# A change to a kernel

A Trainium2 kernel in raw Bass. Each change is traced through the code before it is run; then its result is given, and at the end why.

## The inputs

The reference program's inputs, by name, type and shape:

~~~text
x: float32 [8, 224, 512]
ctx_1024: float32 [8, 750, 512]
mask_BxSxS2_bf0: bool [8, 224, 750]
mask_BxS2_bf0: bool [8, 750]
L0_xattn_Wq: float32 [512, 512]
L0_xattn_bq: float32 [512]
L0_xattn_Wk: float32 [512, 512]
L0_xattn_bk: float32 [512]
L0_xattn_Wv: float32 [512, 512]
L0_xattn_bv: float32 [512]
L0_xattn_Wo: float32 [512, 512]
L0_xattn_bo: float32 [512]
L0_ffn_Wg: float32 [8, 512]
L0_ffn_ln_scale: float32 [8, 512]
L0_ffn_ln_bias: float32 [8, 512]
L0_ffn_W1: float32 [8, 512, 128]
L0_ffn_b1: float32 [8, 128]
L0_ffn_W2: float32 [8, 128, 512]
L0_ffn_b2: float32 [8, 512]
L1_xattn_Wqkv: float32 [512, 1536]
L1_xattn_bqkv: float32 [1536]
L1_xattn_Wqkv_aux: float32 [512, 1536]
L1_xattn_bqkv_aux: float32 [1536]
L1_xattn_Wo: float32 [512, 512]
L1_xattn_bo: float32 [512]
L1_xattn_g: float32 [16]
L1_ffn_w_gate: float32 [1536, 512]
L1_ffn_w_up: float32 [1536, 512]
L1_ffn_w_down: float32 [512, 1536]
~~~

## The kernel

This version passes the check below. Parts that the changes do not touch are left out, as marked.

~~~python
from contextlib import ExitStack
import concourse.bass as bass
from concourse import mybir
F32 = mybir.dt.float32
F32R = mybir.dt.float32r
BF16 = mybir.dt.bfloat16
U8 = mybir.dt.uint8
ALU = mybir.AluOpType
ACT = mybir.ActivationFunctionType
AX = mybir.AxisListType
RMAX = bass.bass_isa.ReduceOp.max
P = 128
B, S, D, S2 = 8, 224, 512, 750
H, DH = 16, 32
HG = P // DH
G = H // HG
C = D // P
T = 112
TB = S // T
NT = B * TB
KC = (S2 + P - 1) // P
SP2 = KC * P
VW = DH + 1
E, HID = 8, 128
FF = 1536
FI = FF // P
EPS = 1e-5
MASKED = -float(2.0 ** 100)
SCALE = float(DH) ** -0.5
def f32(ap):
    return ap.bitcast(F32)
class Phase:
# ... lines 33 to 42 left out
    def sb(self, name, shape, dt=F32):
        return self.stack.enter_context(self.nc.sbuf_tensor(f"{self.name}_{name}", shape, dt))
    def ps(self, name, shape, dt=F32):
        return self.stack.enter_context(self.nc.psum_tensor(f"{self.name}_{name}", shape, dt))
    def sem(self, name, start=0):
        self.semaphores.append(self.nc.alloc_semaphore(f"{self.name}_{name}"))
        if start:
            self.nc.gpsimd.sem_inc(self.semaphores[-1], start)
        return self.semaphores[-1]
    def sems(self, name, n, start=0):
        return [self.sem(f"{name}{i}", start) for i in range(n)]
# ... lines 54 to 56 left out
    def __init__(self, ph, weights, raw_cols=C * D):
        self.src = weights
        self.hi = [ph.sb(f"w{i}h", [P, w.shape[1], w.shape[2]], F32R) for i, w in enumerate(weights)]
        self.lo = [ph.sb(f"w{i}l", [P, w.shape[1], w.shape[2]], F32R) for i, w in enumerate(weights)]
        self.raw = ph.sb("wraw", [P, 2, raw_cols])
        self.loaded = ph.sems("w_loaded", 2)
# ... lines 63 to 81 left out
    def wait(self, pe):
        pe.wait_ge(self.lo_done, len(self.src))
# ... lines 84 to 89 left out
def ctx_projections(nc, ctx_t, weights, bk, bv, k_scr, v_scr):
    HALF = (376, 374)
    PER = 2 * G * 2 + 2 * KC
    BANKS = 8
    with Phase(nc, "cp") as ph:
# ... lines 95 to 97 left out
        kst = [ph.sb(f"kst{i}", [P, 2, S2], F32R) for i in range(G)]
        vst = ph.sb("vst", [P, 4, H, VW])
# ... lines 100 to 105 left out
        passed = ph.sem("passed")
# ... lines 107 to 179 left out
        def _(act):
            w.split_hi(act)
            act.wait_ge(consts, 32)
            with act.Fori(0, B // 2) as i:
                for p in range(2):
                    b = i * 2 + p
                    for l in range(2):
                        for g in range(G):
                            act.wait_ge(k_stored[g], 1 + b * 32 + 16 * l)
                            for half in range(2):
                                n = (l * G + g) * 2 + half
                                lo = half * HALF[0]
# ... lines 192 to 196 left out
        def _(dve):
# ... lines 198 to 203 left out
            with dve.Fori(0, B // 2) as i:
                for p in range(2):
                    b = i * 2 + p
                    for l in range(2):
                        for g in range(G):
                            for half in range(2):
                                n = (l * G + g) * 2 + half
                                lo = half * HALF[0]
# ... lines 212 to 226 left out
class LayerNormStats:
    def __init__(self, ph, twice=False):
# ... lines 229 to 264 left out
    def on_pool(self, pool):
# ... lines 266 to 269 left out
        first = t[9] if self.twice else self.rstd[:, :]
# ... lines 271 to 283 left out
def batch_pairs(engine, body):
    with engine.Fori(0, B // 2 - 1) as i:
        for p in range(2):
            body(i * 2 + p, p, False)
    for p in range(2):
        body(B - 2 + p, p, p == 1)
class TransposedTokens:
# ... lines 291 to 295 left out
        self.ident = ph.sb("ident", [P, P])
        self.ident_done = ph.sem("ident_done")
        self.xn_ready, self.xt_ready = ph.sem("xn_ready"), ph.sem("xt_ready")
        self.hi, self.lo = ph.sem("xt_hi"), ph.sem("xt_lo", start=1)
# ... lines 300 to 306 left out
    def pe_transpose(self, pe, b, p):
        pe.wait_ge(self.xn_ready, b * TB + TB)
        pe.wait_ge(self.lo, 1 + b)
        for t in range(TB):
            for c in range(C):
                last = pe.transpose(self.ps[:, c // 2, c % 2 * S + t * T:c % 2 * S + (t + 1) * T],
# ... lines 313 to 321 left out
def token_projections(nc, name, x, x_src, weights, bq, bv, q_scr, v_scr):
    NP = 1 if len(weights) == 1 else 2
    with_v = len(weights) == 3
    PER = NP * G + (TB if with_v else 0)
    BANKS = 4
    with Phase(nc, name) as ph:
# ... lines 328 to 331 left out
        vst = ph.sb("vst", [T, TB, H, VW])
# ... lines 333 to 370 left out
        def _(pe):
            pe.wait_ge(tt.ident_done, 2)
            tt.pe_transpose(pe, 0, 0)
            w.wait(pe)
            def body(b, p, last):
                if not last:
                    tt.pe_transpose(pe, b + 1, 1 - p)
                pe.wait_ge(tt.lo, 1 + b + 1)
                n = 0
                for i in range(NP):
                    for g in range(G):
                        pe.wait_ge(bank_free, b * PER + (n + 1))
                        three_passes(pe, ps[:, (p * PER + n) % BANKS, 0:S],
                                     lambda a, c: (w.hi[i], w.lo[i])[a][:, c, g * P:(g + 1) * P],
                                     lambda a, c: tt.xt[p][a][:, c, :]).then_inc(tile_ready, 1)
                        n += 1
                for t in range(TB if with_v else 0):
                    pe.wait_ge(bank_free, b * PER + (n + 1))
                    three_passes(pe, ps[0:T, (p * PER + n) % BANKS, :],
                                 lambda a, c: tt.xt[p][a][:, c, t * T:(t + 1) * T],
                                 lambda a, c: (w.hi[2], w.lo[2])[a][:, c, :]).then_inc(tile_ready, 1)
                    n += 1
            batch_pairs(pe, body)
        @block.scalar
        def _(act):
# ... lines 396 to 398 left out
            def body(b, p, last):
                if not last:
                    act.wait_ge(tile_ready, 1 + b * PER)
                    tt.act_hi(act, b + 1, 1 - p)
                for n in range(NP * G):
                    act.wait_ge(stored[n % G], 1 + b * 16 * NP + 16 * (n // G))
                    act.wait_ge(tile_ready, 1 + b * PER + (n + 1))
                    act.activation(stage[n % G][:, 0, :], ps[:, (p * PER + n) % BANKS, 0:S], ACT.Identity,
                                   bias=bq_sb[:, n // G, n % G:n % G + 1]).then_inc(hi_done, 1)
            batch_pairs(act, body)
        @block.vector
        def _(dve):
            dve.memset(vst[:, :, :, :], 1.0).then_inc(ones, 1)
            dve.memset(credit[:, 0:1], 0.0).then_inc(bank_free, BANKS)
            if x_src is not None:
# ... lines 414 to 420 left out
            def body(b, p, last):
                if not last:
                    dve.wait_ge(tile_ready, 1 + b * PER)
                    tt.dve_normalise(dve, x, b + 1, 1 - p)
                    tt.dve_lo(dve, b + 1, 1 - p)
                for n in range(NP * G):
                    dve.wait_ge(hi_done, b * NP * G + (n + 1))
                    dve.scalar_tensor_tensor(stage[n % G][:, 1, :], ps[:, (p * PER + n) % BANKS, 0:S],
                                             bq_sb[:, n // G, n % G:n % G + 1], f32(stage[n % G][:, 0, :]),
                                             ALU.add, ALU.subtract).then_inc(bank_free, 1)
                for t in range(TB if with_v else 0):
                    n = NP * G + t
                    dve.wait_ge(v_stored[t], 1 + b * 16)
                    dve.wait_ge(tile_ready, 1 + b * PER + (n + 1))
                    dve.tensor_tensor(vst[:, t, :, 0:DH],
                                      ps[0:T, (p * PER + n) % BANKS, :].rearrange("p (h d) -> p h d", h=H),
                                      bv_sb[0:T, :].rearrange("p (h d) -> p h d", h=H),
                                      ALU.add).then_inc(bank_free, 1)
# ... lines 439 to 460 stand in the diff
        bo_sb = ph.sb("bo", [T, D])
        credit = ph.sb("credit", [P, 4])
        slot = ph.ps("slot", [P, 2, 1024])
        st_ps = ph.ps("st_ps", [P, 3, 512])
# ... lines 465 to 476 stand in the diff
            mbt = [ph.sb(f"mbt{i}", [P, KC, S], BF16) for i in range(2)]
            m_raw, mt_raw = ph.sb("m_raw", [T, TB, S2], U8), ph.sb("mt_raw", [P, KC, S], U8)
            kp_raw, kpt_raw = ph.sb("kp_raw", [T, S2], U8), ph.sb("kpt_raw", [P, KC], U8)
            kpb, kptb = ph.sb("kpb", [T, S2], BF16), ph.sb("kptb", [P, KC])
            mask_loaded, mask_conv = ph.sem("mask_loaded"), ph.sem("mask_conv", start=1)
        if gates is not None:
            gate_raw, gate = ph.sb("gate_raw", [T, H]), [ph.sb(f"gate{i}", [T, H]) for i in range(3)]
# ... lines 484 to 489 stand in the diff
        def _(sp):
            w.load(sp)
            sp.dma_start(bo_sb[:, :], bo).then_inc(consts, 16)
            if gates is not None:
                sp.dma_start(gate_raw[:, :], gates).then_inc(consts, 16)
            sp.wait_ge(init, INIT)
            sp.wait_ge(ident_done, 3 + G)
            def body(b, p, last):
                if masks:
                    sp.wait_ge(mask_conv, 1 + b * NM)
                    sp.sem_inc(passed, 1)
                    attn_mask, attn_mask_t, key_mask, key_mask_t = masks
                    full = KC - 1
                    sp.dma_start(m_raw[:, :, :], attn_mask[bass.ds(b, 1)].rearrange(
                        "b (t p) k -> p (b t) k", p=T)).then_inc(mask_loaded, 16)
                    sp.dma_start(mt_raw[:, 0:full, :], attn_mask_t[bass.ds(b, 1), 0:full * P, :].rearrange(
                        "b (c p) s -> p (b c) s", p=P)).then_inc(mask_loaded, 16)
                    sp.dma_start(mt_raw[0:S2 - full * P, full, :], attn_mask_t[
                        bass.ds(b, 1), full * P:S2, :].rearrange("b p s -> p (b s)")).then_inc(mask_loaded, 16)
                    sp.dma_start(kp_raw[:, :], key_mask[bass.ds(b, 1), :].to_broadcast([T, S2])).then_inc(
                        mask_loaded, 16)
                    sp.dma_start(kpt_raw[:, :], key_mask_t[:, bass.ds(b, 1), :].rearrange(
                        "p b c -> p (b c)")).then_inc(mask_loaded, 16)
                for ui, (src, g) in enumerate(units):
                    keys, k_of, v_of = sources[src]
                    full = (keys - 1) // P
                    sp.wait_ge(pv_done, b * NU * HG + HG * (ui + 1))
# ... lines 517 to 530 stand in the diff
        def _(pool):
# ... lines 532 to 677 stand in the diff
            dve.memset(credit[:, 1:2], 0.0).then_inc(pv_done, CREDIT)
            for g in range(G):
                for lo, hi in pads:
                    dve.memset(f32(kst[g][0:96, :, lo:hi]), 0.0).then_inc(init, 1)
            if masks:
                dve.memset(mt_raw[:, :, :].rearrange("p c s -> p (c s)"), 1).then_inc(init, 1)
            if gates is not None:
                dve.wait_ge(gate_done, 1)
                dve.tensor_scalar(gate[1][:, :], gate[0][:, :], 1.0, None, ALU.add).then_inc(gate_done, 1)
                dve.wait_ge(gate_done, 2)
                dve.reciprocal(gate[0][:, :], gate[1][:, :]).then_inc(gate_done, 1)
                dve.wait_ge(gate_done, 3)
                dve.tensor_scalar(gate[2][:, :], gate[0][:, :], -1.0, 1.0, ALU.mult, ALU.add).then_inc(gate_done, 1)
                dve.wait_ge(gate_done, 4)
            w.split_lo(dve)
            dve.wait_ge(consts, 16 * (2 if gates is not None else 1))
# ... lines 694 to 768 stand in the diff
        tt = TransposedTokens(ph, ln)
        w1_raw = ph.sb("w1_raw", [P, 2, C, HID])
        w1_sc = ph.sb("w1_sc", [P, 2, C, HID])
        w1h, w1l = [ph.sb(f"w1{x_}", [P, E, C, HID], F32R) for x_ in "hl"]
        w2_raw = ph.sb("w2_raw", [P, 2, D])
        w2h, w2l = [ph.sb(f"w2{x_}", [P, E, D], F32R) for x_ in "hl"]
        wg_sb, sc_sb, bi_sb = ph.sb("wg", [P, C, E]), ph.sb("sc", [P, C, E]), ph.sb("bi", [P, C, E])
# ... lines 776 to 783 left out
        hot_t = ph.sb("hot_t", [E, S])
        hid = [ph.sb(f"hid{i}", [P, S]) for i in range(2)]
        hm = [ph.sb(f"hm{i}", [P, S]) for i in range(2)]
        hh = [[ph.sb(f"h{x_}{p}", [P, E, S], F32R) for x_ in "hl"] for p in range(2)]
# ... lines 788 to 792 left out
        w1_loaded, w2_loaded = ph.sems("w1_loaded", 2), ph.sems("w2_loaded", 2)
# ... lines 794 to 804 left out
        def _(sp):
            for dst, src in ((wg_sb[:, :, :], wg), (sc_sb[:, :, :], ln_scale), (bi_sb[:, :, :], ln_bias),
                             (b1_sb[:, :], b1), (b2_sb[:, :], b2)):
                sp.dma_start(dst, src).then_inc(consts, 16)
# ... lines 809 to 816 left out
        def _(pool):
            identity(pool, tt.ident, tt.ident_done)
# ... lines 819 to 821 left out
            pool.affine_select(out=sel[:, :, :], in_=sel[:, :, :], compare_op=ALU.not_equal, fill=1.0, base=0,
# ... lines 823 to 827 left out
        def _(pe):
            pe.wait_ge(tt.ident_done, 2)
            pe.wait_ge(consts, 80)
            for e in range(E):
                pe.wait_ge(w1_loaded[e % 2], 16 * (e // 2 + 1))
                for c in range(C):
                    mm = pe.matmul(small[:, e:e + 1], w1_raw[:, e % 2, c, :], bi_sb[:, c, e:e + 1],
                                   start=c == 0, stop=c == C - 1)
                mm.then_inc(bias_ready, 1)
            tt.pe_transpose(pe, 0, 0)
            def body(b, p, last):
# ... lines 839 to 844 left out
                for t in range(TB):
                    mm = three_passes(pe, small[0:T, t * E:(t + 1) * E],
# ... lines 847 to 858 left out
                for t in range(TB):
                    mm = pe.transpose(small[0:E, 64 + t * T:64 + (t + 1) * T], hot[:, t, :], tt.ident[0:T, 0:T])
# ... lines 861 to 871 left out
                for e in range(E):
                    pe.wait_ge(h_lo, b * E + (e + 1))
                    for t in range(TB):
                        for a, w in ((0, w2h), (0, w2l), (1, w2h)):
                            mm = pe.matmul(y_ps[0:T, t, :], hh[p][a][:, e, t * T:(t + 1) * T], w[:, e, :],
# ... lines 877 to 880 left out
        def _(act):
# ... lines 882 to 891 left out
            def body(b, p, last):
                if not last:
                    act.wait_ge(y_ready, 1 + b)
                    tt.act_hi(act, b + 1, 1 - p)
                for e in range(E):
                    act.wait_ge(hid_ready, b * E + (e + 1))
                    if e >= 2:
                        act.wait_ge(h_masked, 1 + b * E + (e - 1))
                    else:
                        act.wait_ge(h_masked, 1 + b * E)
                    act.activation(hid[e % 2][:, :], hid_ps[e % 2][:, 0:S], ACT.Gelu,
                                   bias=b1f[:, e:e + 1]).then_inc(gelu_done, 1)
            batch_pairs(act, body)
        @block.vector
        def _(dve):
# ... lines 907 to 927 left out
            def body(b, p, last):
# ... lines 929 to 932 left out
                done = 0
                def link(ins):
                    nonlocal done
                    ins.then_inc(gate_step, 1)
                    done += 1
                    dve.wait_ge(gate_step, b * STEPS + done)
# ... lines 939 to 960 left out
                xb = x[:, bass.ds(b * TB, TB), :]
# ... lines 962 to 968 left out
def quantised_input(nc, x, x_scr, xq_hi, xq_lo, sx):
    with Phase(nc, "fq") as ph:
# ... lines 971 to 974 left out
        ident = ph.sb("ident", [P, P])
        ps = ph.ps("ps", [P, 2, 512])
        ident_done, norm, amax, scale = ph.sem("ident_done"), ph.sem("norm"), ph.sem("amax"), ph.sem("scale")
# ... lines 978 to 1045 left out
        self.lo = [ph.sb(f"w_lo{i}", [P, C, P], F32R) for i in range(2)]
        self.ps = ph.ps("w_ps", [P, C, P])
        self.loaded = ph.sems("w_loaded", 2)
        self.step = ph.sem("w_step")
# ... lines 1050 to 1058 left out
        done = 0
        def link(ins):
            nonlocal done
            ins.then_inc(self.step, 1)
            done += 1
            dve.wait_ge(self.step, n * self.STEPS + done)
# ... lines 1065 to 1075 left out
    def transpose(self, pe, n, ident):
        pe.wait_ge(self.step, n * self.STEPS + self.STEPS)
        pe.wait_ge(self.lo_done, 1 + n)
        for c in range(C):
            mm = pe.transpose(self.ps[:, c, :], self.deq[:, c * P:(c + 1) * P], ident[:, :])
        mm.then_inc(self.turned, 1)
# ... lines 1082 to 1088 left out
def up_and_gate(nc, w_up, w_gate, w_down, xq_hi, xq_lo, sx, gate, umax, gmax, up_scr, down_scr):
    NTOK = B * S
# ... lines 1091 to 1095 left out
        ident = ph.sb("ident", [P, P])
# ... lines 1097 to 1205 left out
def activation_and_down(nc, x_scr, up_scr, down_scr, gate, umax, gmax, sx, out):
    NTOK = B * S
# ... lines 1208 to 1223 left out
        passed = ph.sem("passed")
# ... lines 1225 to 1298 left out
            def link(ins):
                ins.then_inc(st, 1)
                count[0] += 1
                dve.wait_ge(st, count[0])
# ... lines 1303 to 1388 left out
def quantised_ffn(nc, x_stack, x, w_up, w_gate, w_down, x_scr, up_scr, down_scr, out):
    NTOK = B * S
# ... lines 1391 to 1397 left out
            gate = x_stack.enter_context(nc.sbuf_tensor("gate", [P, FI, NTOK], F32, side="right"))
# ... lines 1399 to 1437 left out
    keys = a["ctx_1024"].shape[1]
# ... lines 1439 to 1474 left out
~~~

## The check

Each version is built for the chip and then run in the instruction-level simulator with its race detector on. The run must end, and the outputs must be finite and agree with the reference within bounds. A version can fail by a data race, a semaphore race, a deadlock, NaN or inf, wrong values, a read of memory that it has not written, or a refusal by the build. The simulator fills memory that was never written with NaN and refuses most reads of bytes that still belong to an earlier tile. The race detector takes semaphore waits and drains, with what follows from them, as order. Queue order serves between TensorE's matmuls and transposes, except in the row-tile case below; on another engine it does not order a compute instruction's write after an earlier compute instruction's read, whatever the distance. It also counts as data races, when nothing orders them, two engines on one PSUM bank and 32-partition quadrant, reads included; two matmuls from different row tiles of one tiling mode into one bank and quadrant; and two Pool instructions in which different Q7 cores both read or both write the same 16 partitions, the cores being counted from each operand's start partition. A wait on an engine's compute instruction covers its earlier compute instructions. Most reads of SBUF or PSUM bytes last written under another tensor's name are refused, padding included.

## Change 1, to the kernel above

~~~diff
--- before.py
+++ after.py
@@ -439,22 +439,24 @@
             batch_pairs(dve, body)
 def attention(nc, name, x, q_scr, sources, wo, bo, masks=None, gates=None):
     NSRC = len(sources)
-    units = [(src, g) for src in range(NSRC) for g in range(G)]
+    units = [(src, g) for g in range(G) for src in range(NSRC)]
     NU = len(units)
-    SLOTS = (2 * HG + 1) * NU + 2
-    FIRST = 2 * HG + 1
+    NBUF = 4
+    UNIT_SLOTS = 2 * HG + 1
+    SLOTS = UNIT_SLOTS * NU + 2
+    FIRST = 2 * UNIT_SLOTS - 1
     LOADS = 8
     NM = 2 + TB + KC
     with Phase(nc, name) as ph:
         w = SplitWeights(ph, [wo])
-        kst = [ph.sb(f"kst{g}", [97, HG, SP2], F32R) for g in range(G)]
-        qst = [ph.sb(f"qst{g}", [97, HG, S], F32R) for g in range(G)]
-        vst = [ph.sb(f"vst{g}", [P, KC, HG * VW]) for g in range(G)]
+        kst = [ph.sb(f"kst{i}", [97, HG, SP2], F32R) for i in range(NBUF)]
+        qst = [ph.sb(f"qst{i}", [97, HG, S], F32R) for i in range(NBUF)]
+        vst = [ph.sb(f"vst{i}", [P, KC, HG * VW]) for i in range(NBUF)]
         prob = [ph.sb(f"prob{i}", [P, KC, S]) for i in range(2)]
         osb = ph.sb("osb", [T, TB, D])
         part = ph.sb("part", [T, TB, HG, DH])
         ot = [ph.sb(f"ot{x}", [P, C, S], F32R) for x in "hl"]
-        mx = [ph.sb(f"mx{i}", [T, 2 * HG]) for i in range(2)]
+        mx = [ph.sb(f"mx{i}", [T, 2 * HG]) for i in range(NBUF)]
         mrow = [ph.sb(f"mrow{i}", [2 * HG, T], F32R) for i in range(2)]
         rden = [ph.sb(f"rden{i}", [T, TB, HG]) for i in range(3)]
         ident, ident_b = ph.sb("ident", [P, P]), ph.sb("ident_b", [P, P], BF16)
@@ -465,12 +467,12 @@
         o_ps = ph.ps("o_ps", [P, 512])
         o_heads = o_ps[0:T, 0:TB * HG * VW].rearrange("p (t h w) -> p t h w", t=TB, h=HG)
         ident_done, consts, init = ph.sem("ident_done"), ph.sem("consts"), ph.sem("init")
-        loaded = ph.sems("loaded", G)
+        loaded = ph.sems("loaded", NBUF)
         slot_ready, slot_free = ph.sem("slot_ready"), ph.sem("slot_free")
         passed = ph.sem("passed")
         m_stored = ph.sems("m_stored", 2)
         st_ready, exp_done, pv_done = ph.sem("st_ready"), ph.sem("exp_done", start=1), ph.sem("pv_done")
-        o_free, step = ph.sem("o_free", start=1), ph.sem("step")
+        o_free, step_done = ph.sem("o_free", start=1), ph.sem("step_done")
         ot_hi, x_biased = ph.sem("ot_hi"), ph.sem("x_biased")
         if masks:
             mb = [ph.sb(f"mb{i}", [T, TB, S2], BF16) for i in range(2)]
@@ -484,6 +486,34 @@
             gate_done = ph.sem("gate_done")
         CREDIT = 4 * HG
         pads = [(keys, -(-keys // P) * P) for keys, _, _ in sources]
+        PER_BUF = NU // NBUF
+        def slot_of(ui, item, h=0, t=0):
+            at = FIRST + ui * UNIT_SLOTS + (2 if ui else 0)
+            if item == "T":
+                return at
+            if item == "A":
+                return at + 1 + 4
+            if item == "B":
+                return at + 1 + 6 + 1
+            return at + 1 + 2 * h + t + ((h >= 2) + (h >= 3) if ui == 0 else 0)
+        def last_slot(item):
+            return slot_of(NU - 2, "T") + (1 if item == "A" else 2)
+        def ahead(b, p, ui, d, last):
+            if ui + d < NU:
+                return b, p, ui + d
+            return None if last else (b + 1, 1 - p, ui + d - NU)
+        def steps(engine, step, tail):
+            step(0, 0, 0, False, True)
+            def body(b, p, last):
+                for ui in range(1, NU):
+                    step(b, p, ui, last, False)
+                if last:
+                    tail(b, p)
+                else:
+                    step(b + 1, 1 - p, 0, False, False)
+            batch_pairs(engine, body)
+        CONVERT = [(NU - 3, h) for h in range(HG)] + [(NU - 2, 0), (NU - 2, 1)]
+        LINKS = [1 + (2 if masks else 0) + (1 if gates is not None else 0) + (src > 0) for src, g in units]
         INIT = G * len(pads) + (1 if masks else 0)
         block = ph.block()
         @block.sync
@@ -517,14 +547,15 @@
                     kh = [k_of(b, part)[g * P:(g + 1) * P, :].rearrange("(h d) k -> d h k", h=HG) for part in (0, 1)]
                     qh = [q_scr[part, g * P:(g + 1) * P, bass.ds(b * S, S)].rearrange("(h d) s -> d h s", h=HG)
                           for part in (0, 1)]
+                    buf = ui % NBUF
                     for row, part in enumerate((0, 1, 0)):
-                        sp.dma_start(f32(kst[g][row * DH:(row + 1) * DH, :, 0:keys]), kh[part]).then_inc(loaded[g], 16)
+                        sp.dma_start(f32(kst[buf][row * DH:(row + 1) * DH, :, 0:keys]), kh[part]).then_inc(loaded[buf], 16)
                     for row, part in enumerate((0, 0, 1)):
-                        sp.dma_start(f32(qst[g][row * DH:(row + 1) * DH, :, :]), qh[part]).then_inc(loaded[g], 16)
+                        sp.dma_start(f32(qst[buf][row * DH:(row + 1) * DH, :, :]), qh[part]).then_inc(loaded[buf], 16)
                     v = v_of(b)[:, g * HG * VW:(g + 1) * HG * VW]
-                    sp.dma_start(vst[g][:, 0:full, :], v[0:full * P, :].rearrange(
-                        "(c p) w -> p c w", p=P)).then_inc(loaded[g], 16)
-                    sp.dma_start(vst[g][0:keys - full * P, full, :], v[full * P:keys, :]).then_inc(loaded[g], 16)
+                    sp.dma_start(vst[buf][:, 0:full, :], v[0:full * P, :].rearrange(
+                        "(c p) w -> p c w", p=P)).then_inc(loaded[buf], 16)
+                    sp.dma_start(vst[buf][0:keys - full * P, full, :], v[full * P:keys, :]).then_inc(loaded[buf], 16)
             with sp.Fori(0, B) as b:
                 body(b, 0, False)
         @block.gpsimd
@@ -532,146 +563,148 @@
             identity(pool, ident, ident_done)
             pool.wait_ge(ident_done, 2)
             pool.tensor_copy(ident_b[:, :], ident[:, :]).then_inc(ident_done, 1)
-            for g in range(G):
+            for g in range(NBUF):
                 pool.wait_ge(ident_done, 3 + g)
                 pool.memset(f32(kst[g][96:97, :, :]), 1.0).then_inc(ident_done, 1)
-            def m_rows(b, ui):
-                if isinstance(b, int) and b == 0 and ui == 0:
-                    pool.wait_ge(slot_free, 2 + FIRST)
-                    pool.sem_inc(passed, 1)
-                elif ui == 0:
-                    pool.wait_ge(slot_free, b * SLOTS + (2 + FIRST - 2))
-                    pool.sem_inc(passed, 1)
-                else:
-                    pool.wait_ge(slot_free, b * SLOTS + (2 + FIRST + ui * (2 * HG + 1)))
-                    pool.sem_inc(passed, 1)
-                g = units[ui][1]
-                pool.dma_start(f32(qst[g][96:97, :, :]).rearrange("a h (t s) -> a (h t) s", t=TB),
+            def m_rows(b, ui, number):
+                pool.wait_ge(slot_free, number + 3)
+                pool.sem_inc(passed, 1)
+                pool.dma_start(f32(qst[ui % NBUF][96:97, :, :]).rearrange("a h (t s) -> a (h t) s", t=TB),
                                f32(mrow[ui % 2][:, :])).then_inc(m_stored[ui % 2], 16)
-            m_rows(0, 0)
-            def body(b, p, last):
-                for ui in range(1, NU):
-                    m_rows(b, ui)
-                if not last:
-                    m_rows(b + 1, 0)
-            batch_pairs(pool, body)
+            m_rows(0, 0, 2 * HG)
+            def step(b, p, ui, last, first):
+                if (nxt := ahead(b, p, ui, 1, last)):
+                    m_rows(nxt[0], nxt[2], b * SLOTS + slot_of(ui, "T"))
+            steps(pool, step, lambda b, p: None)
         @block.tensor
         def _(pe):
             pe.wait_ge(ident_done, 3)
-            def slot_number(b, ui, j):
-                return b * SLOTS + (ui * (2 * HG + 1) + j)
-            def parity(p, n):
-                return (p * SLOTS + n) % 2
-            def score_tile(b, p, ui, h, t, base, psb):
-                src, g = units[ui]
-                keys = sources[src][0]
-                s = 2 * h + t
-                pe.wait_ge(slot_free, base + (s + 1))
-                par = (psb + s) % 2
-                for lo in range(0, keys, 512):
-                    n = min(512, keys - lo)
-                    last = pe.matmul(slot[0:T, par, lo:lo + n], qst[g][0:96, h, t * T:(t + 1) * T],
-                                     kst[g][0:96, h, lo:lo + n], start=True, stop=not masks)
+            def score_tiles(b, p, ui, h, n0, more=0):
+                keys, k, q = sources[units[ui][0]][0], kst[ui % NBUF], qst[ui % NBUF]
+                for t in range(TB):
+                    pe.wait_ge(slot_free, n0 + (t + 1))
+                    par = (parity0 + t) % 2
+                    for lo in range(0, keys, 512):
+                        n = min(512, keys - lo)
+                        last = pe.matmul(slot[0:T, par, lo:lo + n], q[0:96, h, t * T:(t + 1) * T],
+                                         k[0:96, h, lo:lo + n], start=True, stop=not masks)
+                        if masks:
+                            last = pe.matmul(slot[0:T, par, lo:lo + n], ident_b[0:T, 0:T],
+                                             mb[p][:, t, lo:lo + n], start=False, stop=True)
+                    last.then_inc(slot_ready, 1 + (more if t == TB - 1 else 0))
+            def transpose_maxima(ui, number, par):
+                pe.wait_ge(slot_free, number + 1)
+                pe.transpose(slot[0:2 * HG, par, 0:T], mx[ui % NBUF][:, :], ident[0:T, 0:T]).then_inc(slot_ready, 1)
+            def unit_loaded(b, ui):
+                pe.wait_ge(loaded[ui % NBUF], b * (16 * LOADS * PER_BUF) + 16 * LOADS * (ui // NBUF + 1))
+            def transposed_scores(b, p, ui, h):
+                keys, k, q = sources[units[ui][0]][0], kst[ui % NBUF], qst[ui % NBUF]
+                nch = (keys + P - 1) // P
+                at = 0
+                if nch > 2 or h == 0:
+                    pe.wait_ge(exp_done, b * NU * HG + (1 + ui * HG + h))
+                elif h == 3:
+                    pe.wait_ge(exp_done, b * NU * HG + (1 + ui * HG + 1))
+                if nch <= 2:
+                    at = h % 3
+                for c in range(nch):
+                    out = st_ps[:, at + c // 2, c % 2 * S:c % 2 * S + S]
+                    mm = pe.matmul(out, k[:, h, c * P:(c + 1) * P], q[:, h, :], start=True, stop=not masks)
                     if masks:
-                        last = pe.matmul(slot[0:T, par, lo:lo + n], ident_b[0:T, 0:T],
-                                         mb[p][:, t, lo:lo + n], start=False, stop=True)
-                last.then_inc(slot_ready, 1)
-            def max_transpose(ui, base, psb):
-                pe.wait_ge(slot_free, base + (2 * HG + 2))
-                par = (psb + 2 * HG) % 2
-                pe.transpose(slot[0:2 * HG, par, 0:T], mx[ui % 2][:, :], ident[0:T, 0:T]).then_inc(slot_ready, 1)
-            def phase1_ready(b, ui):
-                src, g = units[ui]
-                pe.wait_ge(loaded[g], b * (16 * LOADS * NSRC) + 16 * LOADS * (src + 1))
-                if masks and ui == 0:
-                    pe.wait_ge(mask_conv, 1 + b * NM + NM)
-            phase1_ready(0, 0)
-            for h in range(HG):
+                        mm = pe.matmul(out, ident_b[:, :], mbt[p][:, c, :], start=False, stop=True)
+                mm.then_inc(st_ready, 1)
+            def probabilities_times_v(n, ui, h):
+                keys, v = sources[units[ui][0]][0], vst[ui % NBUF]
+                nch = (keys + P - 1) // P
+                pe.wait_ge(exp_done, n + 1)
                 for t in range(TB):
-                    score_tile(0, 0, 0, h, t, 0, 0)
-            max_transpose(0, 0, 0)
-            def body(b, p, last):
-                for ui, (src, g) in enumerate(units):
-                    keys = sources[src][0]
-                    nch = (keys + P - 1) // P
-                    follows = not (last and ui == NU - 1)
-                    nb, np_, nu = (b, p, ui + 1) if ui + 1 < NU else (b + 1, 1 - p, 0)
-                    base = b * SLOTS + (FIRST + ui * FIRST)
-                    psb = p * SLOTS + FIRST + ui * FIRST
-                    def probabilities_times_v(h):
-                        k = ui * HG + h
-                        pe.wait_ge(exp_done, 1 + b * NU * HG + (k + 1))
-                        if h == 0:
-                            pe.wait_ge(o_free, 1 + b * NU + ui)
-                        for t in range(TB):
-                            for c in range(nch):
-                                m = min(P, keys - c * P)
-                                last_mm = pe.matmul(o_heads[:, t, h, :], prob[h % 2][0:m, c, t * T:(t + 1) * T],
-                                                    vst[g][0:m, c, h * VW:(h + 1) * VW],
-                                                    start=c == 0, stop=c == nch - 1)
-                        last_mm.then_inc(pv_done, 1)
-                    if follows:
-                        phase1_ready(nb, nu)
-                    pe.wait_ge(m_stored[ui % 2], b * (8 * NU) + 16 * (ui // 2 + 1))
-                    for h in range(HG):
-                        if h == HG - 1 and follows:
-                            max_transpose(nu, base, psb)
-                        pe.wait_ge(exp_done, 1 + b * NU * HG + (ui * HG + h))
-                        for c in range(nch):
-                            out = st_ps[:, c // 2, c % 2 * S:c % 2 * S + S]
-                            last_mm = pe.matmul(out, kst[g][:, h, c * P:(c + 1) * P], qst[g][:, h, :],
-                                                start=True, stop=not masks)
-                            if masks:
-                                last_mm = pe.matmul(out, ident_b[:, :], mbt[p][:, c, :], start=False, stop=True)
-                        last_mm.then_inc(st_ready, 1)
-                        if h >= 1:
-                            probabilities_times_v(h - 1)
-                        if follows:
-                            for nh in ((0, 1), (2,), (3,), ())[h]:
-                                for t in range(TB):
-                                    score_tile(nb, np_, nu, nh, t, base, psb)
-                    probabilities_times_v(HG - 1)
-                base = b * SLOTS + (FIRST + NU * FIRST) - (FIRST if last else 0)
-                psb = p * SLOTS + FIRST + NU * FIRST - (FIRST if last else 0)
-                pe.wait_ge(o_free, 1 + b * NU + NU)
-                pe.wait_ge(slot_free, base + 1)
-                par = psb % 2
+                    for c in range(nch):
+                        m = min(P, keys - c * P)
+                        mm = pe.matmul(o_heads[:, t, h, :], prob[h % 2][0:m, c, t * T:(t + 1) * T],
+                                       v[0:m, c, h * VW:(h + 1) * VW], start=c == 0, stop=c == nch - 1)
+                mm.then_inc(pv_done, 1)
+            def outputs_transposed(number, par):
+                pe.wait_ge(slot_free, number + 1)
                 for t in range(TB):
                     for c in range(C):
                         at = c // 2 * 512 + c % 2 * S + t * T
                         tr = pe.transpose(slot[:, par, at:at + T], osb[:, t, c * P:(c + 1) * P], ident[0:T, 0:T])
                 tr.then_inc(slot_ready, 1)
-                w.wait(pe)
-                pe.wait_ge(slot_free, base + 3)
-                par = (psb + 1) % 2
+            def outputs_times_wo(number, par):
+                pe.wait_ge(slot_free, number + 1)
                 for t in range(TB):
                     mm = three_passes(pe, slot[0:T, par, t * D:(t + 1) * D],
                                       lambda a, c: ot[a][:, c, t * T:(t + 1) * T],
                                       lambda a, c: (w.hi[0], w.lo[0])[a][:, c, :])
                 mm.then_inc(slot_ready, 1)
-            batch_pairs(pe, body)
+            unit_loaded(0, 0)
+            if masks:
+                pe.wait_ge(mask_conv, 1 + NM)
+            parity0 = 0
+            for h in range(HG):
+                score_tiles(0, 0, 0, h, 2 * h)
+            transpose_maxima(0, 2 * HG, 0)
+            unit_loaded(0, 1)
+            parity0 = 1
+            for h in range(HG):
+                score_tiles(0, 0, 1, h, 2 * HG + 1 + 2 * h)
+            w.wait(pe)
+            def step(b, p, ui, last, first):
+                nonlocal parity0
+                nxt, nxt2 = ahead(b, p, ui, 1, last), ahead(b, p, ui, 2, last)
+                if nxt2:
+                    unit_loaded(nxt2[0], nxt2[2])
+                    if masks and nxt2[2] == 0:
+                        pe.wait_ge(mask_conv, nxt2[0] * NM + (NM + 1))
+                pe.wait_ge(m_stored[ui % 2], b * (8 * NU) + 16 * (ui // 2 + 1))
+                for h in range(HG):
+                    k = b * NU * HG + (ui * HG + h)
+                    transposed_scores(b, p, ui, h)
+                    if h == 0 and nxt:
+                        n = slot_of(ui, "T")
+                        transpose_maxima(nxt[2], b * SLOTS + n, n % 2)
+                    if not (first and h == 0):
+                        if h == 1 and not first:
+                            pe.wait_ge(o_free, b * NU + (ui + 1))
+                        probabilities_times_v(k, (ui - (h == 0)) % NU, (h - 1) % HG)
+                    if nxt2:
+                        n = slot_of(ui, "tile", h)
+                        parity0 = n % 2
+                        score_tiles(*nxt2, h, b * SLOTS + n, 1 if first and h in (1, 2) else 0)
+                    if ui == 0 and not first:
+                        if h == 1:
+                            outputs_transposed(b * SLOTS + slot_of(0, "A"), slot_of(0, "A") % 2)
+                        if h == 2:
+                            outputs_times_wo(b * SLOTS + slot_of(0, "B"), slot_of(0, "B") % 2)
+            def tail(b, p):
+                probabilities_times_v(B * NU * HG, NU - 1, HG - 1)
+                pe.wait_ge(o_free, 1 + B * NU)
+                outputs_transposed(b * SLOTS + last_slot("A"), last_slot("A") % 2)
+                outputs_times_wo(b * SLOTS + last_slot("B"), last_slot("B") % 2)
+            steps(pe, step, tail)
         @block.scalar
         def _(act):
             if gates is not None:
                 act.wait_ge(consts, 32)
                 act.activation(gate[0][:, :], gate_raw[:, :], ACT.Exp, scale=-1.0).then_inc(gate_done, 1)
             w.split_hi(act)
-            def body(b, p, last):
-                for ui, (src, g) in enumerate(units):
-                    nch = (sources[src][0] + P - 1) // P
-                    for h in range(HG):
-                        k = ui * HG + h
-                        act.wait_ge(st_ready, b * NU * HG + (k + 1))
-                        act.wait_ge(pv_done, b * NU * HG + (k + CREDIT - 1))
-                        act.activation(prob[h % 2][:, 0:nch, :].rearrange("p (a c) s -> p a (c s)", c=2),
-                                       st_ps[:, 0:nch // 2, 0:2 * S], ACT.Exp, scale=SCALE).then_inc(exp_done, 1)
-                base = b * SLOTS + (FIRST + NU * FIRST) - (FIRST if last else 0)
-                par = (p * SLOTS + FIRST + NU * FIRST - (FIRST if last else 0)) % 2
-                act.wait_ge(slot_ready, base + 1)
+            def outputs_hi(n, par):
+                act.wait_ge(slot_ready, n + 1)
                 act.activation(ot[0][:, :, :].rearrange("p (a c) s -> p a (c s)", a=2),
                                slot[:, par, :].rearrange("p (a n) -> p a n", a=2)[:, :, 0:2 * S],
                                ACT.Identity).then_inc(ot_hi, 1)
-            batch_pairs(act, body)
+            def step(b, p, ui, last, first):
+                nch = (sources[units[ui][0]][0] + P - 1) // P
+                for h in range(HG):
+                    k = ui * HG + h
+                    at = h % 3 if nch <= 2 else 0
+                    act.wait_ge(st_ready, b * NU * HG + (k + 1))
+                    act.wait_ge(pv_done, b * NU * HG + (k + CREDIT - 1))
+                    act.activation(prob[h % 2][:, 0:nch, :].rearrange("p (a c) s -> p a (c s)", c=2),
+                                   st_ps[:, at:at + nch // 2, 0:2 * S], ACT.Exp, scale=SCALE).then_inc(exp_done, 1)
+                    if ui == 0 and h == 1 and not first:
+                        outputs_hi(b * SLOTS + slot_of(0, "A"), slot_of(0, "A") % 2)
+            steps(act, step, lambda b, p: outputs_hi(b * SLOTS + last_slot("A"), last_slot("A") % 2))
         @block.vector
         def _(dve):
             dve.memset(credit[:, 0:1], 0.0).then_inc(slot_free, 2)
@@ -694,75 +727,100 @@
             with dve.Fori(0, NT) as n:
                 xt = x[:, bass.ds(n, 1), :].rearrange("p a d -> p (a d)")
                 dve.tensor_tensor(xt, xt, bo_sb[:, :], ALU.add).then_inc(x_biased, 1)
-            def convert_masks(b, p):
-                dve.wait_ge(mask_loaded, b * 80 + 80)
-                dve.tensor_scalar(kpb[:, :], kp_raw[:, :], MASKED, None, ALU.mult).then_inc(mask_conv, 1)
-                dve.tensor_scalar(kptb[:, :], kpt_raw[:, :], MASKED, None, ALU.mult).then_inc(mask_conv, 1)
-                dve.wait_ge(mask_conv, 1 + b * NM + 2)
+            def convert_masks(b, p, part):
+                if part == 0:
+                    dve.wait_ge(mask_loaded, b * 80 + 80)
+                    dve.tensor_scalar(kpb[:, :], kp_raw[:, :], MASKED, None, ALU.mult).then_inc(mask_conv, 1)
+                    dve.tensor_scalar(kptb[:, :], kpt_raw[:, :], MASKED, None, ALU.mult).then_inc(mask_conv, 1)
+                elif part <= TB:
+                    if part == 1:
+                        dve.wait_ge(mask_conv, b * NM + 3)
+                    dve.scalar_tensor_tensor(mb[p][:, part - 1, :], m_raw[:, part - 1, :], MASKED, kpb[:, :],
+                                             ALU.mult, ALU.add).then_inc(mask_conv, 1)
+                else:
+                    for c in range((part - 1 - TB) * 2, (part - TB) * 2):
+                        dve.tensor_scalar(mbt[p][:, c, :], mt_raw[:, c, :], MASKED, kptb[:, c:c + 1],
+                                          ALU.mult, ALU.add).then_inc(mask_conv, 1)
+            def maxima(ui, h, n0, par0, more=0):
+                keys = sources[units[ui][0]][0]
                 for t in range(TB):
-                    dve.scalar_tensor_tensor(mb[p][:, t, :], m_raw[:, t, :], MASKED, kpb[:, :],
-                                             ALU.mult, ALU.add).then_inc(mask_conv, 1)
-                for c in range(KC):
-                    dve.tensor_scalar(mbt[p][:, c, :], mt_raw[:, c, :], MASKED, kptb[:, c:c + 1],
-                                      ALU.mult, ALU.add).then_inc(mask_conv, 1)
-            def maxima(ui, base, psb):
-                keys = sources[units[ui][0]][0]
-                for s in range(2 * HG):
-                    dve.wait_ge(slot_ready, base + (s + 1))
-                    dve.tensor_reduce(mx[ui % 2][:, s:s + 1], slot[0:T, (psb + s) % 2, 0:keys], AX.X, ALU.max,
-                                      negate=True).then_inc(slot_free, 1)
-                dve.wait_ge(slot_ready, base + (2 * HG + 1))
-                dve.tensor_copy(mrow[ui % 2][:, :], slot[0:2 * HG, (psb + 2 * HG) % 2, 0:T]).then_inc(slot_free, 1)
-            if masks:
-                convert_masks(0, 0)
-            maxima(0, 0, 0)
-            def body(b, p, last):
-                NSTEP = NU * (3 if masks else 2) + sum(1 for s, g in units if s > 0)
-                done = 0
-                for ui, (src, g) in enumerate(units):
-                    if masks and ui == 1 and not last:
-                        convert_masks(b + 1, 1 - p)
-                    nu = (ui + 1) % NU
-                    if not (last and ui == NU - 1):
-                        maxima(nu, b * SLOTS + (FIRST + ui * FIRST), p * SLOTS + FIRST + ui * FIRST)
-                    def link(ins):
-                        nonlocal done
-                        ins.then_inc(step, 1)
-                        done += 1
-                        dve.wait_ge(step, b * NSTEP + done)
-                    dve.wait_ge(pv_done, b * NU * HG + (CREDIT + HG * (ui + 1)))
-                    link(dve.reciprocal(rden[0][:, :, :], o_heads[:, :, :, DH]))
-                    scale = rden[0]
-                    if masks:
-                        link(dve.tensor_scalar(rden[1][:, :, :], mx[ui % 2][:, :].rearrange("p (h t) -> p t h", t=TB),
-                                               -MASKED / 2, None, ALU.is_lt))
-                        link(dve.tensor_tensor(rden[2][:, :, :], rden[0][:, :, :], rden[1][:, :, :], ALU.mult))
-                        scale = rden[2]
-                    if gates is not None:
-                        gs = gate[2 if src == 0 else 0][:, g * HG:(g + 1) * HG].unsqueeze(1).to_broadcast([T, TB, HG])
-                        link(dve.tensor_tensor(rden[2][:, :, :], rden[0][:, :, :], gs, ALU.mult))
-                        scale = rden[2]
-                    scale = scale[:, :, :].unsqueeze(3).to_broadcast([T, TB, HG, DH])
-                    dst = osb[:, :, g * P:(g + 1) * P].rearrange("p t (h d) -> p t h d", h=HG)
-                    if src == 0:
-                        dve.tensor_tensor(dst, o_heads[:, :, :, 0:DH], scale, ALU.mult).then_inc(o_free, 1)
-                    else:
-                        dve.tensor_tensor(part[:, :, :, :], o_heads[:, :, :, 0:DH], scale, ALU.mult).then_inc(step, 1)
-                        done += 1
-                        dve.wait_ge(step, b * NSTEP + done)
-                        dve.tensor_tensor(dst, dst, part[:, :, :, :], ALU.add).then_inc(o_free, 1)
-                base = b * SLOTS + (FIRST + NU * FIRST) - (FIRST if last else 0)
-                psb = p * SLOTS + FIRST + NU * FIRST - (FIRST if last else 0)
-                dve.wait_ge(ot_hi, b + 1)
+                    dve.wait_ge(slot_ready, n0 + (t + 1))
+                    dve.tensor_reduce(mx[ui % NBUF][:, h * TB + t:h * TB + t + 1], slot[0:T, (par0 + t) % 2, 0:keys],
+                                      AX.X, ALU.max, negate=True).then_inc(slot_free, 1 + (more if t == TB - 1 else 0))
+            def maxima_to_row(ui, number, par):
+                dve.wait_ge(slot_ready, number + 1)
+                dve.tensor_copy(mrow[ui % 2][:, :], slot[0:2 * HG, par, 0:T]).then_inc(slot_free, 1)
+            def finalise(b, ui):
+                src, g = units[ui]
+                done = sum(LINKS[:ui])
+                def link(ins):
+                    nonlocal done
+                    ins.then_inc(step_done, 1)
+                    done += 1
+                    dve.wait_ge(step_done, b * sum(LINKS) + done)
+                dve.wait_ge(pv_done, b * NU * HG + (CREDIT + HG * (ui + 1)))
+                link(dve.reciprocal(rden[0][:, :, :], o_heads[:, :, :, DH]))
+                scale = rden[0]
+                if masks:
+                    link(dve.tensor_scalar(rden[1][:, :, :], mx[ui % NBUF][:, :].rearrange("p (h t) -> p t h", t=TB),
+                                           -MASKED / 2, None, ALU.is_lt))
+                    link(dve.tensor_tensor(rden[2][:, :, :], rden[0][:, :, :], rden[1][:, :, :], ALU.mult))
+                    scale = rden[2]
+                if gates is not None:
+                    gs = gate[2 if src == 0 else 0][:, g * HG:(g + 1) * HG].unsqueeze(1).to_broadcast([T, TB, HG])
+                    link(dve.tensor_tensor(rden[2][:, :, :], rden[0][:, :, :], gs, ALU.mult))
+                    scale = rden[2]
+                scale = scale[:, :, :].unsqueeze(3).to_broadcast([T, TB, HG, DH])
+                dst = osb[:, :, g * P:(g + 1) * P].rearrange("p t (h d) -> p t h d", h=HG)
+                if src == 0:
+                    dve.tensor_tensor(dst, o_heads[:, :, :, 0:DH], scale, ALU.mult).then_inc(o_free, 1)
+                else:
+                    link(dve.tensor_tensor(part[:, :, :, :], o_heads[:, :, :, 0:DH], scale, ALU.mult))
+                    dve.tensor_tensor(dst, dst, part[:, :, :, :], ALU.add).then_inc(o_free, 1)
+            def outputs_lo(n, par, passed_batches):
+                dve.wait_ge(ot_hi, passed_batches)
                 dve.tensor_tensor(ot[1][:, :, :].rearrange("p (a c) s -> p a (c s)", a=2),
-                                  slot[:, psb % 2, :].rearrange("p (a n) -> p a n", a=2)[:, :, 0:2 * S],
+                                  slot[:, par, :].rearrange("p (a n) -> p a n", a=2)[:, :, 0:2 * S],
                                   f32(ot[0][:, :, :]).rearrange("p (a c) s -> p a (c s)", a=2),
                                   ALU.subtract).then_inc(slot_free, 1)
-                dve.wait_ge(slot_ready, base + 2)
+            def add_outputs(number, par, b):
+                dve.wait_ge(slot_ready, number + 1)
                 xb = x[:, bass.ds(b * TB, TB), :]
-                dve.tensor_tensor(xb, slot[0:T, (psb + 1) % 2, :].rearrange("p (t d) -> p t d", t=TB), xb,
+                dve.tensor_tensor(xb, slot[0:T, par, :].rearrange("p (t d) -> p t d", t=TB), xb,
                                   ALU.add).then_inc(slot_free, 1)
-            batch_pairs(dve, body)
+            if masks:
+                for part_ in range(6):
+                    convert_masks(0, 0, part_)
+            for h in range(HG):
+                maxima(0, h, 2 * h, 0)
+            maxima_to_row(0, 2 * HG, 0)
+            for h in range(HG):
+                maxima(1, h, 2 * HG + 1 + 2 * h, 1)
+            def step(b, p, ui, last, first):
+                nxt, nxt2 = ahead(b, p, ui, 1, last), ahead(b, p, ui, 2, last)
+                if nxt:
+                    n = slot_of(ui, "T")
+                    maxima_to_row(nxt[2], b * SLOTS + n, n % 2)
+                if ui:
+                    finalise(b, ui - 1)
+                elif not first:
+                    finalise(b - 1, NU - 1)
+                for h in range(HG):
+                    if nxt2:
+                        n = slot_of(ui, "tile", h)
+                        maxima(nxt2[2], h, b * SLOTS + n, n % 2, 1 if first and h in (1, 2) else 0)
+                    if masks and not last and (ui, h) in CONVERT:
+                        convert_masks(b + 1, 1 - p, CONVERT.index((ui, h)))
+                    if ui == 0 and not first:
+                        if h == 1:
+                            outputs_lo(b * SLOTS + slot_of(0, "A"), slot_of(0, "A") % 2, b)
+                        if h == 2:
+                            add_outputs(b * SLOTS + slot_of(0, "B"), slot_of(0, "B") % 2, b - 1)
+            def tail(b, p):
+                finalise(b, NU - 1)
+                outputs_lo(b * SLOTS + last_slot("A"), last_slot("A") % 2, B)
+                add_outputs(b * SLOTS + last_slot("B"), last_slot("B") % 2, b)
+            steps(dve, step, tail)
 def experts(nc, x, wg, ln_scale, ln_bias, w1, b1, w2, b2):
     with Phase(nc, "ex") as ph:
         ln = LayerNormStats(ph, twice=True)
~~~

### Trace

1. The diff in order.
 - Constants: `units` becomes group-major. `NBUF = 4`, `UNIT_SLOTS = 9`, `SLOTS = 9*NU + 2`, `FIRST = 17`.
 - Buffers: `kst`, `qst`, `vst` are indexed by `ui % NBUF`; `mx` grows from two to four tiles.
 - Semaphores: `loaded` is per buffer, and `step` becomes `step_done`.
 - New helpers: `slot_of`, `last_slot`, `ahead`, `steps`, `CONVERT`, `LINKS`.
 - SP: loads go to `buf`.
 - Pool: `m_rows` takes a slot number and waits `number + 3`.
 - PE: rebuilt to score two units ahead; touches `slot` banks, `st_ps`, `o_ps`, `mx`, `ot`, `slot_free`, `slot_ready`, `mask_conv`.
 - ACT: uses rotating `st_ps` regions and a delayed `outputs_hi`.
 - DVE: masks are converted in six parts, maxima are two units ahead, and finalise and output addition are delayed.

2. Slot numbering. The prologue uses 0..7 for unit 0, 8 for its transpose, and 9..16 for unit 1, so `FIRST = 17` fits. Step 0 has T = 17, tiles 18, 19, 20, 21, A = 22, tiles 23, 24, B = 25, tiles 26, 27. Step 1 has T = 17 + 9 + 2 = 28. NU is a multiple of 4, so SLOTS is 38 for NU = 4 or 74 for NU = 8. Both are even, so parity without b is right. The numbering closes.

3. Skipped A and B in the first step. `more` is 1 for h = 1 and 2. Tile 21 raises `slot_ready` by 2 and its reduce raises `slot_free` by 2, giving 2 + 22 + 1 = 25. Tile 23 waits for 24; before slot 21 is freed the count is 23. So bank 1 is free before reuse. Tile 24 needs 25, and bank 0's slot 20 is free by then. Tile 26 needs 27: freeing 23 gives 26 and freeing 24 gives 28. This closes by count.

4. Loads. SP waits `pv_done >= b*NU*HG + HG*(ui+1)` against a credit of 16. For ui = 4 that is 20, or four products, which is unit 0 complete. Reuse of buffer 0 is therefore after its last product. For two sources the source is `ui % 2`, and buffer `ui % 4` always holds one source, so its zeroed pads past `keys` stay zero. `PER_BUF` loads of 128 per batch match `unit_loaded`. Closed.

5. What does `slot_free` mean for data other than the slot itself? DVE gives `slot_free` 2 through `credit`. Each consumer adds 1. A wait for n + 1 therefore means n - 1 consumers finished, namely slots 0..n-2. That is right for reusing one of two banks. It does not cover slot n-1.

6. `transpose_maxima` reads all eight columns: `pe.transpose(slot[0:2 * HG, par, 0:T], mx[ui % NBUF][:, :], ...)` after `pe.wait_ge(slot_free, number + 1)`. The prologue calls it with number 8, so the wait is for 9 and slots 0..6 are reduced. Column 7 is written by the reduce of slot 7, `mx[0][:, 7:8]`, whose increment brings `slot_free` to 10. The removed code waited `base + (2 * HG + 2)`, which is 10 for base 0. The new wait is one short.

7. Could another wait cover column 7? Between score tile 7 and the transpose PE has only its wait for 9. Tile 7 itself waits for 8. The earlier `unit_loaded(0, 0)` and the mask wait precede all maxima. A matmul of slot 7 on PE precedes the DVE reduce, not the reverse. Nothing orders the write of `mx[0][:, 7:8]` before the PE read. PE can start as soon as reduce 6 ends, while reduce 7 still runs or is not started. This is an SBUF read-write race between VectorE and TensorE. The Trainium skill's architecture page states that engines run in parallel and synchronise only through semaphores.

8. Does it persist in the steady steps? Step 0 has T = 17 and waits for 18, so slots 0..15 are freed. Slot 16 writes `mx[1]` column 7. PE's `m_stored[0]` wait follows only slot 8, and the `exp_done` wait is met here by its start value and in later steps comes from ACT, which follows `st_ready`. Neither includes reduce 16. The same gap is present at every T.

9. Output transposes and product. In an ordinary step 0, B = at + 8 waits for at + 9, so slots up to at + 6 are freed, including A = at + 5, whose consumer wrote `ot[1]`. That closes. In the tail B = T + 2 and A = T + 1. The wait B + 1 covers slots up to B - 2 = T, not A. `three_passes` then reads `ot`, which ACT and DVE write for A. The removed code waited `base + 3` for slot `base + 1`, one more. This is a second race, at the end of the phase.

10. Pool: `m_rows` waits number + 3, which is slots 0..number, so the `mrow` copy has landed. For number 8 that is 11, as in the removed `2 + FIRST` with FIRST 9. It closes.

11. Mask conversion. NM = 10. At step NU-2, `ahead(..., 2, ...)` gives unit 0 of batch b+1, so PE first waits `mask_conv >= nxt2[0]*NM + 11`, 21 for b = 0. `CONVERT` puts parts 0..3 in step NU-3: two, one, one and two increments, reaching 11 + 6 = 17. Parts 4 and 5 are at `(NU - 2, 0)` and `(NU - 2, 1)`. Before them DVE runs `maxima_to_row` for T of step NU-2, waiting on a `slot_ready` that PE gives only after its mask wait. PE needs 21 while DVE holds 17: a cycle of waits in any call with `masks`. The call sites are left out. It is reached in step NU-2 of batch 0, after the prologue's transpose.

12. `st_ps` regions. With nch <= 2, h = 0, 1, 2 use regions 0, 1, 2. The h = 0 wait is for all earlier exponentials, and h = 3 waits `exp_done` through h = 0 before reusing region 0. With nch 6 every h waits for the previous exponential. Closed. In `o_ps`, the next unit's first product at h = 1 waits `o_free >= b*NU + ui + 1`, which is 1 plus the finalised earlier units. Closed.

13. Weighing. Three faults: the one-short wait on `mx`, certain by happens-before at the first transpose of any attention phase; the mask cycle, later in a masked phase; and the tail's `ot` race, last. The first is met earliest. The unwritten column may also carry NaN, but the unordered read and write of `mx[0][:, 7:8]` comes at that same access. The forecast is a data race there, with the deadlock as the main alternative report.

Verdict before the run: it fails with a data race (chance of passing: 2 in 100).

### Result

The version failed with a data race.

~~~text
RaceCondition: Single-core race (core 0)
WRITE(a0_mx0) without proper synchronization with prior op READ(a0_mx0) which is PE instruction #3169, but this WRITE is only synchronized with PE instructions through #3168.
Prior Instruction I-2867 :  PE Matmult wait:S[a0_slot_free]>=9 out=[dt.float32@a0_slot_set:[[2048, 8], [1, 112]]] in=[dt.float32@a0_ident_set:[[128, 112], [1, 112]], dt.float32@a0_mx0_set:[[8, 112], [1, 8]]] start_tensor_calc=True stop_tensor_calc=True is_transpose=True tile_size=(128, 32) tile_position=(0, 0)  update:S[a0_slot_ready]++1
Current Instruction I-6062 : DVE TensorReduce wait:S[a0_slot_ready]>=8 out=[dt.float32@a0_mx0_set+7:[[8, 112], [1, 1]]] in=[dt.float32@a0_slot_set+1024:[[2048, 112], [1, 750]]] op=AluOpType.max axis=AxisListType.X negate=True  update:S[a0_slot_free]++1
~~~

## Trying a fix

Steps 6 and 7 found this: the PE transpose with `slot_free` >= 9 reads all of `a0_mx0`, while the DVE reduce with `slot_ready` >= 8 writes column `+7`. The repair needs a wait of number + 2. Steps 9 and 11 name two later faults, mended too: the tail's `ot` wait and the mask cycle.

~~~diff
--- before.py
+++ after.py
@@ -594,5 +594,5 @@
                     last.then_inc(slot_ready, 1 + (more if t == TB - 1 else 0))
             def transpose_maxima(ui, number, par):
-                pe.wait_ge(slot_free, number + 1)
+                pe.wait_ge(slot_free, number + 2)
                 pe.transpose(slot[0:2 * HG, par, 0:T], mx[ui % NBUF][:, :], ident[0:T, 0:T]).then_inc(slot_ready, 1)
             def unit_loaded(b, ui):
@@ -632,5 +632,5 @@
                 tr.then_inc(slot_ready, 1)
             def outputs_times_wo(number, par):
-                pe.wait_ge(slot_free, number + 1)
+                pe.wait_ge(slot_free, number + 2)
                 for t in range(TB):
                     mm = three_passes(pe, slot[0:T, par, t * D:(t + 1) * D],
@@ -656,5 +656,7 @@
                     unit_loaded(nxt2[0], nxt2[2])
                     if masks and nxt2[2] == 0:
-                        pe.wait_ge(mask_conv, nxt2[0] * NM + (NM + 1))
+                        pe.wait_ge(mask_conv, nxt2[0] * NM + (TB + 3))
+                if masks and ui == 0 and not first:
+                    pe.wait_ge(mask_conv, b * NM + (NM + 1))
                 pe.wait_ge(m_stored[ui % 2], b * (8 * NU) + 16 * (ui // 2 + 1))
                 for h in range(HG):
~~~

Number + 2 counts the reduce of slot number - 1, which DVE issues before it waits for the transpose, so no cycle arises. The same count covers A in the tail. With masks, TB + 3 is 5: the initial 1, two key conversions and two `mb` rows, all in step NU - 3. The full count is awaited in step 0, before `mbt` is read. The main risk is another hidden fault in a later phase, or in lines left out. Chance of passing: 85 in 100.

The patched version passed the check.

The run confirms that the patched version passes; it was not run on a chip. The patch cures the race on `mx`, and its other hunks mend the tail's `ot` wait and the mask cycle, though no run tested a hunk alone. In an ordinary step 0, `number + 2` in `outputs_times_wo` orders more than needed: it adds the reduce of slot B - 1, a score tile, and gives up that overlap. Only the tail needed it.

## Why change 1 failed

The deciding rule is that a wait of n + 1 on `slot_free` is enough to reuse one of two banks, but does not cover data that the consumer of slot n - 1 writes. It rests on the counts in the code and on the Trainium skill's architecture page. Before the change, `base + (2 * HG + 2)` protected the maxima.

The cycle that step 11 derives, which no run showed by itself, has its own rule: a wait may count only conversions that DVE can reach without anything that PE signals only after the wait, here first the maxima transpose and then the score tiles.

A chip would be harmed by the race too, since the transpose can take a stale column 7, though this is not run.

The trace in hindsight. The forecast of a data race was right. Steps 5 to 7 decided it, with the right column, the wait of 9 and the removed code's 10.

The faults of steps 9 and 11 never showed in a message of their own. The patched version has neither. Its tail waits for B + 2, which covers slot A. Its look-ahead mask wait is `nxt2[0] * NM + (TB + 3)`, 15 for the second batch, which parts 0 to 2 reach (11 + 4). The full wait moves to step 0 of the later batches, and the prologue's wait serves the first. Step 11 left open which calls pass `masks`, as the call sites are left out.

To carry over. When slot waits are rewritten for a two-bank ring, check each wait twice: once for reuse of the bank, and once for every SBUF operand that the consumer of the slot just before produces.
